# Regrouping the one-hot selector tiles (sort and aggregation) into pairs of steps, a smaller repeated number row, and moving the second payload word to ScalarE

A Trainium2 kernel in raw Bass, reviewed for correctness before it was run.

## The reference

~~~python
import numpy as np
import jax
import jax.numpy as jnp
def _softmax(x, axis=-1):
    return jax.nn.softmax(x, axis=axis)
def _gelu(x):
    return jax.nn.gelu(x, approximate=True)
def _silu(x):
    return jax.nn.silu(x)
def _sigmoid(x):
    return jax.nn.sigmoid(x)
def _layernorm(x, axis=-1, eps=1e-05):
    m = jnp.mean(x, axis=axis, keepdims=True)
    v = jnp.var(x, axis=axis, keepdims=True)
    return (x - m) / jnp.sqrt(v + eps)
def _scatter_add(tgt, idx, src, axis=0):
    return tgt.at[idx].add(src)
def _segment_sum(src, seg, n):
    return jax.ops.segment_sum(src, seg, n)
kernel_name = 'mk_gnn_ffn_d1_gnn_r32_45f451'
def setup_inputs(seed: int=0):
    np.random.seed(seed)
    _w = jnp.asarray
    def _rec_inputs():
        import jax
        import jax.numpy as jnp
        _gk = jax.random.key(seed)
        x = -0.0002117 + 1 * jax.random.normal(jax.random.fold_in(_gk, 1), (3125, 256), jnp.float32)
        src = jax.random.randint(jax.random.fold_in(_gk, 2), (50000,), 0, 3125, jnp.int32)
        dst = jax.random.randint(jax.random.fold_in(_gk, 3), (50000,), 0, 3125, jnp.int32)
        _o = jnp.argsort(dst, stable=True)
        src = src[_o]
        dst = dst[_o]
        edge_weight = jax.random.uniform(jax.random.fold_in(_gk, 12), (50000,), jnp.float32, 0.0, 1)
        return (x, src, dst, edge_weight)
    x, src, dst, edge_weight = _rec_inputs()
    def _L0_gnn_setup():
        import jax, jax.numpy as jnp
        import numpy as np
        N_NODES = 3125
        N_EDGES = 100000
        DIM_IN = 256
        DIM_OUT = 256
        key = jax.random.key(seed)
        ks = jax.random.split(key, 8)
        feat_in = jax.random.normal(ks[0], (N_NODES, DIM_IN), dtype=jnp.float32)
        edge_row = jax.random.randint(ks[1], (N_EDGES,), 0, N_NODES, dtype=jnp.int32)
        edge_col = jax.random.randint(ks[2], (N_EDGES,), 0, N_NODES, dtype=jnp.int32)
        edge_val = jax.random.uniform(ks[3], (N_EDGES,), dtype=jnp.float32)
        s1 = 1.0 / np.sqrt(DIM_IN)
        s2 = 1.0 / np.sqrt(DIM_OUT)
        W1 = jax.random.normal(ks[4], (DIM_IN, DIM_OUT), dtype=jnp.float32) * s1
        b1 = jnp.zeros((DIM_OUT,), dtype=jnp.float32)
        W2 = jax.random.normal(ks[5], (DIM_OUT, DIM_OUT), dtype=jnp.float32) * s2
        b2 = jnp.zeros((DIM_OUT,), dtype=jnp.float32)
        eps = jnp.zeros((1,), dtype=jnp.float32)
        offset = jnp.zeros((DIM_OUT,), dtype=jnp.float32)
        scale = jnp.ones((DIM_OUT,), dtype=jnp.float32)
        return {'feat_in': feat_in, 'edge_row': edge_row, 'edge_col': edge_col, 'edge_val': edge_val, 'W1': W1, 'b1': b1, 'W2': W2, 'b2': b2, 'eps': eps, 'offset': offset, 'scale': scale}
    _L0_gnn_all = _L0_gnn_setup()
    _L0_gnn_in = {k: v for k, v in _L0_gnn_all.items() if k in ('W1', 'b1', 'W2', 'b2', 'eps', 'offset', 'scale')}
    del _L0_gnn_all
    def _L0_ffn_setup():
        import jax, jax.numpy as jnp
        import numpy as np
        TOP_K = 2
        LN_EPS = 1e-05
        key = jax.random.key(seed)
        ks = jax.random.split(key, 8)
        B, S, D, E, H = (16, 1024, 256, 8, 1024)
        x = jax.random.normal(ks[0], (B, S, D), dtype=jnp.float32)
        Wr = jax.random.normal(ks[1], (D, E), dtype=jnp.float32) * 0.1
        br = jnp.zeros((E,), dtype=jnp.float32)
        ln_g = jnp.ones((E, D), dtype=jnp.float32)
        ln_b = jnp.zeros((E, D), dtype=jnp.float32)
        W1 = jax.random.normal(ks[2], (E, D, H), dtype=jnp.float32) * (1.0 / np.sqrt(D))
        b1 = jnp.zeros((E, H), dtype=jnp.float32)
        W2 = jax.random.normal(ks[3], (E, H, D), dtype=jnp.float32) * (1.0 / np.sqrt(H))
        b2 = jnp.zeros((E, D), dtype=jnp.float32)
        return {'x': x, 'Wr': Wr, 'br': br, 'ln_g': ln_g, 'ln_b': ln_b, 'W1': W1, 'b1': b1, 'W2': W2, 'b2': b2}
    _L0_ffn_all = _L0_ffn_setup()
    _L0_ffn_in = {k: v for k, v in _L0_ffn_all.items() if k in ('Wr', 'br', 'ln_g', 'ln_b', 'W1', 'b1', 'W2', 'b2')}
    del _L0_ffn_all
    return {'x': x, 'src': src, 'dst': dst, 'edge_weight': edge_weight, 'L0_gnn_W1': _L0_gnn_in['W1'], 'L0_gnn_b1': _L0_gnn_in['b1'], 'L0_gnn_W2': _L0_gnn_in['W2'], 'L0_gnn_b2': _L0_gnn_in['b2'], 'L0_gnn_eps': _L0_gnn_in['eps'], 'L0_gnn_offset': _L0_gnn_in['offset'], 'L0_gnn_scale': _L0_gnn_in['scale'], 'L0_ffn_Wr': _L0_ffn_in['Wr'], 'L0_ffn_br': _L0_ffn_in['br'], 'L0_ffn_ln_g': _L0_ffn_in['ln_g'], 'L0_ffn_ln_b': _L0_ffn_in['ln_b'], 'L0_ffn_W1': _L0_ffn_in['W1'], 'L0_ffn_b1': _L0_ffn_in['b1'], 'L0_ffn_W2': _L0_ffn_in['W2'], 'L0_ffn_b2': _L0_ffn_in['b2']}
def reference(x, src, dst, edge_weight, L0_gnn_W1, L0_gnn_b1, L0_gnn_W2, L0_gnn_b2, L0_gnn_eps, L0_gnn_offset, L0_gnn_scale, L0_ffn_Wr, L0_ffn_br, L0_ffn_ln_g, L0_ffn_ln_b, L0_ffn_W1, L0_ffn_b1, L0_ffn_W2, L0_ffn_b2):
    import jax
    import jax.numpy as jnp
    def _L0_gnn_ref(feat_in, edge_row, edge_col, edge_val, W1, b1, W2, b2, eps, offset, scale):
        import jax, jax.numpy as jnp
        import numpy as np
        N_NODES = 3125
        N_EDGES = 100000
        DIM_IN = 256
        DIM_OUT = 256
        msg = edge_val[:, None] * feat_in[edge_col]
        aggr = jax.ops.segment_sum(msg, edge_row, num_segments=feat_in.shape[0])
        aggr = aggr + (1.0 + eps) * feat_in
        h = jnp.maximum(aggr @ W1 + b1, 0.0) @ W2 + b2
        h = jnp.maximum(h, 0.0)
        mean = jnp.mean(h, axis=1, keepdims=True)
        var = jnp.var(h, axis=1, keepdims=True) + 1e-10
        return (h - mean) * scale * jax.lax.rsqrt(var) + offset
    def _L0_ffn_ref(x, Wr, br, ln_g, ln_b, W1, b1, W2, b2):
        import jax, jax.numpy as jnp
        import numpy as np
        TOP_K = 2
        LN_EPS = 1e-05
        B, S, D = x.shape
        N = B * S
        xt = x.reshape(N, D)
        logits = xt @ Wr + br
        probs = jax.nn.softmax(logits, axis=-1)
        top_p, top_idx = jax.lax.top_k(probs, TOP_K)
        weights = top_p / top_p.sum(axis=-1, keepdims=True)
        mu = xt.mean(axis=-1, keepdims=True)
        var = ((xt - mu) ** 2).mean(axis=-1, keepdims=True)
        xn = (xt - mu) * jax.lax.rsqrt(var + LN_EPS)
        xe = xn[None, :, :] * ln_g[:, None, :] + ln_b[:, None, :]
        h = jax.nn.gelu(jnp.einsum('end,edh->enh', xe, W1) + b1[:, None, :], approximate=False)
        y = jnp.einsum('enh,ehd->end', h, W2) + b2[:, None, :]
        y_tok = jnp.transpose(y, (1, 0, 2))
        sel = jnp.take_along_axis(y_tok, top_idx[:, :, None], axis=1)
        out = (weights[:, :, None] * sel).sum(axis=1)
        return out.reshape(B, S, D)
    x = x + _L0_gnn_ref(_layernorm(x, axis=-1), src, dst, edge_weight, L0_gnn_W1, L0_gnn_b1, L0_gnn_W2, L0_gnn_b2, L0_gnn_eps, L0_gnn_offset, L0_gnn_scale)
    x = x + _L0_ffn_ref(_layernorm(x, axis=-1)[None], L0_ffn_Wr, L0_ffn_br, L0_ffn_ln_g, L0_ffn_ln_b, L0_ffn_W1, L0_ffn_b1, L0_ffn_W2, L0_ffn_b2)[0]
    return x
_drawn_inputs = setup_inputs
def setup_inputs(seed=0):
    import zlib
    import numpy as np
    out = dict(_drawn_inputs(seed))
    spreads = {'L0_gnn_b1': (0.0, 0.1),
     'L0_gnn_b2': (0.0, 0.1),
     'L0_gnn_offset': (0.0, 0.1),
     'L0_gnn_scale': (1.0, 0.2),
     'L0_ffn_br': (0.0, 0.1),
     'L0_ffn_ln_g': (1.0, 0.2),
     'L0_ffn_ln_b': (0.0, 0.1),
     'L0_ffn_b1': (0.0, 0.1),
     'L0_ffn_b2': (0.0, 0.1)}
    factors = {}
    for name, (base, spread) in spreads.items():
        noise = np.random.default_rng([zlib.crc32(name.encode()), seed]).standard_normal(out[name].shape)
        drawn = base * np.exp(spread * noise) if base else spread * noise
        out[name] = jnp.asarray(drawn.astype(out[name].dtype))
    for name, factor in factors.items():
        out[name] = (out[name] * factor).astype(out[name].dtype)
    return out
~~~

## The kernel before

This version passed the check below.

Parts that the change does not touch are left out, as marked.

~~~python
from contextlib import ExitStack
import numpy as np
import concourse.bass as bass
from concourse import mybir
ALU = mybir.AluOpType
ACT = mybir.ActivationFunctionType
AX_X = mybir.AxisListType.X
F32 = mybir.dt.float32
F16 = mybir.dt.float16
BF16 = mybir.dt.bfloat16
I32 = mybir.dt.int32
U32 = mybir.dt.uint32
P = 128
def moe_gnn_program(nc, x, src, dst, edge_weight, gW1, gb1, gW2, gb2, geps, goffset, gscale,
                    Wr, br, ln_g, ln_b, W1, b1, W2, b2, sum_d):
    N, D = x.shape
    E = src.shape[0]
    NE, _, H = W1.shape
    KC, HC = D // P, H // P
    NT = (N + P - 1) // P
    LAST = N - (NT - 1) * P
    NB = NT
    EC = (E + P - 1) // P
    EFULL = E // P
    EREST = E - EFULL * P
    CH = (80, 104, 104, EC - 288)
    NCH = len(CH)
    HB = 8
    T0 = [sum(CH[:c]) for c in range(NCH)]
    SN = [-(-(C + NB - 1) // HB) * HB for C in CH]
    SB = [sum(SN[:c]) for c in range(NCH)]
    STEPS = sum(SN)
    CMAX = max(CH) + max(CH) % 2
    assert max(SN) <= P and all(t % HB == 0 for t in T0)
    RG = 20
    RING = 32
    LEAD = 2 * HB
    SWB = 3
    LAG = 5
    SR = 2 * HB
    PACK = 4
    KOFF = (NT // 2 + 1) * P
    BIG = float(1 << 20)
    SHIFT = 14
    LOW = 11
    XSCALE = 1024.0
    KTOP = 2
    LN_EPS, GNN_EPS = 1e-5, 1e-10
    RC = KTOP * NT
    FT = (N * KTOP + NE * (P - 1)) // P
    XR = 4
    FT += -FT % XR
    WSCALE = 32.0
    WE = 2 * KC * H
    assert WE == 2 * HC * D
    PREP2 = 3
    LATE = (4, 5, 6, 7, 3)
    G = 5
    assert NT % G == 0
    xl_d = nc.dram_tensor("xl_d", (N, 2 * D), F16, kind="Internal").ap()
    xn_d = nc.dram_tensor("xn_d", (N + P, D), F32, kind="Internal").ap()
    biasrow_d = nc.dram_tensor("biasrow_d", (3, (NE + 1) * D), BF16, kind="Internal").ap()
    with ExitStack() as ctx:
        def sb(name, shape, dt):
            return ctx.enter_context(nc.sbuf_tensor(name, shape, dt))
        def sem(name):
            return ctx.enter_context(nc.semaphore(name))
        bank = [ctx.enter_context(nc.psum_tensor(f"bank{i}", [P, 512], F32)) for i in range(8)]
        Wall = sb("Wall", [P, 2 * NE * WE], F16)
        RA = sb("RA", [P, (NT + 1) * D], F32)
        RB = sb("RB", [P, NT * D], F32)
# ... lines 72 to 80 left out
        x_in = f32view(Wall, w2f, NT * D).rearrange("p (t d) -> p t d", d=D)
        x_parts = f32view(Wall, w2f + NT * D, NT * D).bitcast(F16).rearrange("p (t d) -> p t d", d=2 * D)
        ring = f32view(Wall, 2 * w2f - RING * D, RING * D).bitcast(F16)
        acc = RA[:, :].rearrange("p (t d) -> p t d", d=D)
        h2, xn = acc, acc
        x1 = RB[:, :].rearrange("p (t d) -> p t d", d=D)
        at = w2f + PREP2 * WE // 2
        gw1 = f32view(Wall, at, KC * D).rearrange("p (c n) -> p c n", c=KC)
# ... lines 89 to 95 left out
        for k in range(2):
            e_oh.append(f32view(Wall, at, CMAX * NB // 2).bitcast(F16).rearrange("p (b t) -> p b t", b=NB))
            at += CMAX * NB // 2
        N2 = 32 + NB
        spread_d = []
        for k in range(3):
            spread_d.append(f32view(Wall, at, RG * NB // 2).bitcast(F16)[0:N2, :].rearrange("p (b t) -> p b t", b=NB))
            at += RG * NB // 2
        blk_rep = f32view(Wall, at, RG * NB // 2).bitcast(F16).rearrange("p (b t) -> p b t", b=NB)
        own_rep = f32view(Wall, at + RG * NB // 2, RG * NB // 2).bitcast(F16)[0:N2, :].rearrange("p (b t) -> p b t", b=NB)
        at += RG * NB
        incl, base = (f32view(Wall, at + k * P, P)[0:NB, :] for k in range(2))
        base_i, high_i = (f32view(Wall, at + k * P, P).bitcast(I32)[0:NB, :] for k in range(2, 4))
        at += 4 * P
        base_h = f32view(Wall, at, P // 2).bitcast(F16)[0:N2, :]
        at += P // 2
        unit_h = f32view(Wall, at, P // 2).bitcast(F16)[0:N2, :]
        own_h = f32view(Wall, at + P // 2, P // 2).bitcast(F16)[0:N2, 0:NB]
        at += P
        PAY = 4
        at += at % 2
        pay = [f32view(Wall, at + k * (EC + 1), EC) for k in range(2)]
        pay_h = [w.bitcast(F16).rearrange("p (c two) -> p c two", two=2) for w in pay]
        at += 2 * (EC + 1)
        lane_h, step_h = (f32view(Wall, at + k * (EC + 1) // 2, (EC + 1) // 2).bitcast(F16) for k in range(2))
        at += EC + 1
        lo_hot, hi_hot = (f32view(Wall, at + k * SR * P // 2, SR * P // 2).bitcast(F16)
                          .rearrange("p (s n c) -> p s n c", s=2, c=HB) for k in range(2))
        at += SR * P
        lo_word = f32view(Wall, at, SR * 2 * P).rearrange("p (s k n) -> p s k n", s=SR, k=2)
        at += SR * 2 * P
        pos_f, step_f = (f32view(Wall, at + k * P, P) for k in range(2))
        pos_i, pos_j = (f32view(Wall, at + k * P, P).bitcast(I32) for k in range(2, 4))
        at += 4 * P
        blk_h = f32view(Wall, at, (EC + 1) // 2).bitcast(F16)[:, 0:EC]
        at += (EC + 1) // 2
        blk_i = f32view(Wall, at, EC).bitcast(I32)
        at += EC
        off_zero = f32view(Wall, at, EC)
        at += EC
# ... lines 136 to 139 left out
        at += 4 * P
        sel = f32view(Wall, at, P).bitcast(F16)[0:NB, :]
        at += P
        after = f32view(Wall, at, P).bitcast(F16)[0:NB, :]
        at += P
        row_t = f32view(Wall, at, P)[0:1, :]
        row_i = f32view(Wall, at + P, P)[0:1, :].bitcast(I32)
        at += 2 * P
        small25 = f32view(Wall, at, 64)[0:NB, :]
        at += 64
        assert at <= w2f
        rank_s, first_n, last_n, pairs_n, some_n, ends_n, starts_n, delta_n, shift_n, down_n = (
            small25[:, k:k + 1] for k in range(10))
        first_i, last_i = (small25[:, k:k + 1].bitcast(I32) for k in range(12, 14))
        down_h, delta_h = (small25[:, k:k + 1].bitcast(F16)[:, 0:1] for k in range(14, 16))
        tile_col = f32view(Wall, at, 1)
        w_max = f32view(Wall, at + 1, 2)
        w_top = f32view(Wall, at + 3, 1)[0:1, :]
        w_exp = f32view(Wall, at + 4, 2).bitcast(I32)
        at += 8
        assert at <= w2f
        rec_all = gbuf[:, :, :].rearrange("p a d -> p (a d)")
        rec_i = rec_all[:, 0:EC].bitcast(I32)
        at = EC + 1
        rec_key, rec_w = (rec_all[:, at + k * STEPS // 2:at + (k + 1) * STEPS // 2].bitcast(F16) for k in range(2))
        rec_r = rec_all[:, at + STEPS:at + 2 * STEPS]
        at += 2 * STEPS
        above_big = rec_all[:, at:at + P // 2].bitcast(BF16)
        assert at + P // 2 <= 8 * D
        SWF = SWB * HB * P
        TABF = STEPS + STEPS // PACK
        REPF = HB * P // 2
        XEARLY = (NT * D - SWF - TABF - REPF) // D
        Sw = RB[:, NT * D - SWF:NT * D].bitcast(F16).rearrange("p (s k n c) -> p s k n c", s=SWB, k=2, c=HB)
        rep = RB[:, NT * D - SWF - TABF - REPF:NT * D - SWF - TABF].bitcast(F16).rearrange("p (n c) -> p n c", c=HB)
        blk_tab, slot_tab = (RB[0:1, NT * D - SWF - lo:NT * D - SWF - hi].bitcast(I32) for lo, hi in ((STEPS, 0), (TABF, STEPS)))
        xs = [RA[:, q * D:(q + 1) * D] for q in range(XR)]
        at = XR * D
        xhi, xlo, hhi, hlo, h32, ysb = [], [], [], [], [], []
        for q in range(2):
            for lst, n in ((xhi, D // 2), (xlo, D // 2), (hhi, H // 2), (hlo, H // 2)):
                lst.append(RA[:, at:at + n].bitcast(F16))
                at += n
            h32.append(RA[:, at:at + H])
            at += H
            ysb.append(RA[:, at:at + D])
            at += D
        assert at <= NT * D
        stages = [stage[:, :], f32view(Wall, (NE - 1) * WE // 2, KC * H)]
        def w2_staged(a, load=0):
            return stages[load % 2][:, a * H:(a + 1) * H].rearrange("p (c d) -> p c d", d=D)
        aggT, h1T, xT = ([rec_all[:, (2 * k + q) * D:(2 * k + q + 1) * D] for q in range(2)] for k in range(3))
        ident = sb("ident", [P, P], F32)
        ones = sb("ones", [P, P], F32)
        above = sb("above", [P, P], F32)
        upto = sb("upto", [32, 32], F32)
        iota_i = RA[:, 0:HB * P].bitcast(I32)
        iota_f = sb("iota_f", [P, P], F32)
        iota_h = sb("iota_h", [P, 256], F16)
        tile_at = sb("tile_at", [P, NT], F32)
        part_i = sb("part_i", [P, 1], F32)
        zero_h = sb("zero_h", [P, 256], F16)
        one_h = sb("one_h", [P, 1], F16)
        one_b = sb("one_b", [3, P], BF16)
        w_scale = sb("w_scale", [P, 1], F32)
        w_back = sb("w_back", [P, 1], F32)
        small = sb("small", [P, 4 * P], F32)
        exp_tab = sb("exp_tab", [1, FT // XR], I32)
        exp_row = sb("exp_row", [1, FT + XR + FT // XR], F32)
        biasT = sb("biasT", [P, P], F32)
        b1T = sb("b1T", [P, NE * HC], F32)
        BC = (NE + 1) * D // P
# ... lines 212 to 214 left out
        spare = sb("spare", [P, 1], F32)
        slot_tok = sb("slot_tok", [P, FT], I32)
        slot_gate = sb("slot_gate", [P, FT], F32)
        eps1 = sb("eps1", [P, 1], F32)
# ... lines 219 to 229 left out
        at += 96
        room_i, room_f = small[:, at:at + 33].bitcast(I32), small[:, at + 34:at + 67]
        at += 68
        past = small[0:32, at:at + P].bitcast(F16)
        assert at + P <= 4 * P
        rows_in = stage[:, 0:P]
        e_key, e_idx = (stage[:, (k + 1) * 400:(k + 1) * 400 + EC].bitcast(I32) for k in range(2))
        ew = stage[:, 1200:1200 + EC]
        rt = gbuf[:, :, :].rearrange("p a d -> p (a d)")
# ... lines 239 to 247 left out
        gate = rt[:, 900:900 + 2 * NT].rearrange("p (k t) -> p k t", k=2)
        r_oh = rt[:, 1400:1400 + NE * RC // 2].bitcast(F16)
        r_cum = rt[:, 1600:1600 + NE * RC // 2].bitcast(F16)
        r_pos = rt[:, 0:NE * RC]
        r_posf = rslice(2, RC)
        pos_hi, pos_lo, node_no = (rt[:, 450 + 50 * k:450 + 50 * k + RC] for k in range(3))
        pos_n = rslice(3, RC).bitcast(I32)
        slot_lo = RB[:, :].rearrange("p (c n) -> p c n", n=P)
        slot_hi = RA[:, 0:RC * 2 * FT].rearrange("p (c k n) -> p c k n", k=2, n=FT)
        SCH = RC // 5
        edges_in = sem("edges_in")
# ... lines 259 to 363 left out
        FULL = (NT - 1) * P
        STORES = 16 * 2 * (NT // G + 1)
# ... lines 366 to 387 left out
        CONV = [(e, k, a) for e in range(NE) for k in range(2 if e < PREP2 else 1) for a in range(2)]
        CONV_LOAD = {}
        for e, k, a in CONV:
            CONV_LOAD.setdefault((e, k), len(CONV_LOAD))
        CONV_AT = {6 + (SN[-1] - 12) // 11 * (j // 2) + 5 * (j % 2): j for j in range(len(CONV))}
# ... lines 393 to 395 left out
        LATE_AT = {2 + 4 * j: j for j in range(2 * (len(LATE) - 1))}
        @block.sync
        def _(sp):
# ... lines 399 to 428 left out
            for rows in (xn_d, sum_d):
                for h in range(KC):
                    sp.dma_start(rows[N:N + P, h * P:(h + 1) * P], zrow).then_inc(spare_zeroed, 16)
            sp.wait_ge(xl_stored, 16 * (NT // G + 1))
            sp.wait_ge(acc_set, NT // G)
# ... lines 434 to 463 left out
            for g in range(NT // G):
                if g < len(LATE):
                    sp.wait_ge(w_done, len(CONV) + 2 * g)
                    load_w2(LATE[g], LATE_LOAD(g))
                for rows, dst_d, ready in ((x1, sum_d, x1_done), (xn, xn_d, norm_out)):
                    sp.wait_ge(ready, G * (g + 1))
                    last = g == NT // G - 1
                    full = G - 1 if last else G
                    at = g * G * P
                    sp.dma_start(dst_d[at:at + full * P, :].rearrange("(t p) d -> p t d", p=P),
                                 rows[:, G * g:G * g + full, :]).then_inc(rows_stored, 16)
                    if last:
                        sp.dma_start(dst_d[FULL:N, :], rows[0:LAST, NT - 1, :]).then_inc(rows_stored, 16)
            sp.wait_ge(slot_hi_built, RC // SCH)
            sp.dma_start(b2rows, biasrow_d[:, 0:NE * D]).then_inc(b2_in, 16)
# ... lines 479 to 481 left out
        def _(pool):
# ... lines 483 to 492 left out
            pool.nop().then_inc(const_done, 1)
            link(pool.iota(iota_i[:, 0:256], [[1, 256]], base=0, channel_multiplier=0))
            link(pool.tensor_copy(iota_h[:, :], iota_i[:, 0:256]))
            pool.memset(one_h[:, :], 1.0)
            pool.memset(ones[:, :], 1.0)
            pool.memset(above[:, :], 1.0)
            pool.memset(upto[:, :], 1.0)
            pool.tensor_copy(iota_f[:, :], iota_i[:, 0:P])
            link(pool.memset(ident[:, :], 0.0))
            pool.affine_select(out=ident[:, :], in_=ident[:, :], compare_op=ALU.not_equal, fill=1.0, base=0,
                               pattern=[[-1, P]], channel_multiplier=1)
            pool.affine_select(out=above[:, :], in_=above[:, :], compare_op=ALU.is_ge, fill=0.0, base=-1,
                               pattern=[[1, P]], channel_multiplier=-1)
            link(pool.affine_select(out=upto[:, :], in_=upto[:, :], compare_op=ALU.is_ge, fill=0.0, base=0,
                                    pattern=[[1, 32]], channel_multiplier=-1))
            link(pool.tensor_scalar(above_big[:, :], ident[:, :], BIG, None, ALU.mult))
            link(pool.tensor_tensor(above_big[:, :], above_big[:, :], above[:, :], ALU.add))
            link(pool.iota(iota_i[:, 0:1], [[1, 1]], base=0, channel_multiplier=1))
            link(pool.tensor_copy(part_i[:, :], iota_i[:, 0:1]))
            link(pool.tensor_scalar(down_n, part_i[0:NB, :], -1.0, float(NB), ALU.mult, ALU.add))
            link(pool.tensor_copy(down_h, down_n))
            pool.memset(zero_h[:, :], 0.0)
            link(pool.memset(rows_in, 0.0))
            pool.nop().then_inc(const_done, 1)
            link(pool.iota(iota_i[:, 0:NT], [[1, NT]], base=0, channel_multiplier=0))
            pool.tensor_scalar(tile_at[:, :], iota_i[:, 0:NT], float(P), None, ALU.mult)
            pool.tensor_scalar(spare[:, :], part_i[:, :], float(N + 1), None, ALU.add)
            link(pool.memset(one_b[:, :], 1.0))
            link(pool.memset(unit_h, 0.0))
            link(pool.memset(unit_h[0:NB, :], 1.0))
            link(pool.memset(unit_h[32:N2, :], float(1 << LOW)))
            link(pool.memset(base_h, 0.0))
            link(pool.memset(own_h, 0.0))
            link(pool.tensor_copy(own_h[0:NB, :], ident[0:NB, 0:NB]))
            link(pool.tensor_copy(own_h[32:N2, :], ident[32:N2, 32:N2]))
            pool.nop().then_inc(const_done, 1)
            link(pool.iota(iota_i[:, 0:HB * P], [[1, P], [0, HB]], base=P, channel_multiplier=0))
            link(pool.tensor_copy(rep, iota_i[:, 0:HB * P].rearrange("p (n c) -> p n c", c=HB)))
            pool.nop().then_inc(const_done, 1)
            link(pool.tensor_copy(own_rep, own_h.rearrange("p (b a) -> p b a", a=1).to_broadcast([N2, NB, RG])))
            link(pool.tensor_copy(blk_rep, iota_h[:, 0:NB].rearrange("p (b a) -> p b a", a=1).to_broadcast([P, NB, RG])))
            pool.nop().then_inc(const_done, 1)
            for t in range(NT):
                pool.wait_ge(hi_rows, t + 1)
                pool.tensor_scalar(x_in[:, t, :], x_in[:, t, :], rstd[:, t:t + 1], nmr[:, t:t + 1], ALU.mult, ALU.add
                                   ).then_inc(xl_rows, 1)
                pool.wait_ge(xl_rows, t + 1)
                pool.tensor_tensor(x_parts[:, t, D:2 * D], x_in[:, t, :], x_parts[:, t, 0:D], ALU.subtract).then_inc(xl_done, 1)
            pool.wait_ge(xl_done, NT)
            pool.wait_ge(eps_ready, 1)
            for g in range(NT // G):
                rows = slice(G * g, G * (g + 1))
                pool.tensor_tensor(acc[:, rows, :], x_in[:, rows, :],
                                   eps1[:, 0:1].rearrange("p (a b) -> p a b", a=1).to_broadcast([P, G, D]), ALU.mult).then_inc(acc_set, 1)
            pool.wait_ge(acc_set, NT // G)
            pool.wait_ge(xl_stored, 16 * (NT // G + 1))
            for c in range(NCH):
                pool.wait_ge(recs_taken, c + 1)
                for t in range(T0[c], T0[c] + CH[c]):
                    if t >= RING:
                        of = max(k for k in range(NCH) if T0[k] <= t - RING)
                        k = t - RING - T0[of]
                        pool.wait_ge(agg_mm, SB[of] + (SN[of] if k == CH[of] - 1 else k + NB))
                    pool.indirect_dma_start(
                        out=ring[:, t % RING * 2 * D:(t % RING + 1) * 2 * D], out_offset=None, in_=xl_d,
# ... lines 558 to 560 left out
            for g in range(NT // G):
                pool.wait_ge(x_early, 16)
                if G * (g + 1) > XEARLY:
                    pool.wait_ge(x_late, 32)
                rows = x1[:, G * g:G * (g + 1), :]
                pool.tensor_tensor(rows, rows, gof_bc.rearrange("p (a d) -> p a d", a=1).to_broadcast([P, G, D]),
                                   ALU.add).then_inc(x_shift, 1)
            for t in range(NT):
# ... lines 569 to 573 left out
            for c in range(0, RC, 2):
                pool.tensor_scalar(slot_lo[:, c, :], iota_f[:, :], pos_lo[:, c:c + 1], None, ALU.is_equal
                                   ).then_inc(slot_lo_built, 1)
            pool.wait_ge(slots_ready, 1)
# ... lines 578 to 596 left out
        def _(pe):
# ... lines 598 to 616 left out
            def row_of_codes(c):
                pe.wait_ge(codes_ready, c + 1)
                mm(ranks[0:1, 192:192 + SN[c]], down_h, sel[:, 0:SN[c]], start=True, stop=True)
                mm(ranks[0:1, 320:320 + SN[c]], delta_h, sel[:, 0:SN[c]], start=True, stop=True)
                mm(ranks[0:SN[c], 450:451], sel[:, 0:SN[c]], delta_h, start=True, stop=True).then_inc(code_row, 1)
            def places(c, k):
                n = sum(groups(j) for j in range(c)) + k
# ... lines 624 to 645 left out
            def sort_step(c, k):
                n, s = T0[c] + k, (T0[c] + k) % SR
                pe.wait_ge(words_built, n + 1)
                if n % HB == 0:
                    pe.wait_ge(sort_built, n // HB + 1)
                if c and k == 0:
                    pe.wait_ge(idx_out, c)
                if k == 0:
                    for j in range(PAY):
                        mm(bank[0][:, j * P:j * P + SN[c]], zero_h[:, 0:P], zero_h[:, 0:SN[c]],
                           start=True, stop=False, skip_group_check=True)
                for j in range(PAY):
                    half = lo_word[:, s, j // 2, :].bitcast(F16).rearrange("p (n two) -> p n two", two=2)[:, :, 1 - j % 2]
                    m = mm(bank[0][:, j * P:j * P + SN[c]], half, hi_hot[:, n // HB % 2, 0:SN[c], n % HB],
                           start=False, stop=k == CH[c] - 1, skip_group_check=True)
                m.then_inc(sort_mm, 1)
            def turn_indices(c):
                pe.wait_ge(idx_out, c + 1)
                nc.tensor.transpose(misc[0:SN[c], 0:P], idx_s[:, 0:SN[c]], ident[:, :]).then_inc(idx_turned, 1)
            def indices_by_tile(c):
                pe.wait_ge(idx_back, c + 1)
                mm(misc[:, P:P + CH[c]], idx_t[0:SN[c], :], tile_hot[c % 2][0:SN[c], 0:CH[c]], start=True, stop=True).then_inc(idx_mm, 1)
            words = {}
            def ring_slot(c, i):
                h, k = divmod(SB[c] + i, PACK)
                if k == 0:
# ... lines 672 to 674 left out
                                                  skip_runtime_bounds_check_because="a word holds PACK slots of the ring")
                return (words[h] // RING ** k) % RING * (2 * D)
            def agg_step(c, i):
                n = SB[c] + i
                at = pe.snap(ring_slot(c, i))
                pe.wait_ge(sw_built, n + 1)
                if n >= 3:
                    pe.wait_ge(agg_added, n - 2)
                if i < CH[c]:
                    t = T0[c] + i
                    pe.wait_ge(gathered[t % RING], 16 * (t // RING + 1))
                o = bank[1 + n % 3][:, 0:D]
                high, low = (Sw[:, n // HB % SWB, k, :, n % HB] for k in range(2))
                mm(o, high, ring[:, bass.ds(at, D)], start=True, stop=False)
                mm(o, low, ring[:, bass.ds(at, D)], start=False, stop=False)
                mm(o, high, ring[:, bass.ds(at + D, D)], start=False, stop=True).then_inc(agg_mm, 1)
            def ln_b_product(j):
                e, k, a = CONV[j]
                load = CONV_LOAD[e, k]
                pe.wait_ge(staged[load % 2], 16 * (load // 2 + 1))
                if j:
                    pe.wait_ge(w_done, j)
                for hc in range(HC // 2):
                    for kc in range(KC):
                        w = kc * H + (HC // 2 * a + hc) * P
# ... lines 700 to 724 left out
            for c in range(NCH):
                k = 0
                for i in range(SN[c]):
                    agg_step(c, i)
                    if c + 1 < NCH:
# ... lines 730 to 825 left out
            def down(t, q, ex):
# ... lines 827 to 830 left out
                for hc in range(HC):
# ... lines 832 to 836 left out
                    if hc == HC - 2:
                        last = hlo[q][:, (HC - 1) * P:HC * P]
                        mm(bank[4 + q][:, 0:D], last, Wall[:, bass.ds(ew2 + (HC - 1) * 2 * D, D)], start=False, stop=False)
                    if hc == 0:
                        mm(bank[4 + q][:, 0:D], one_b[:, :], b2rows[:, bass.ds(eb, D)], start=False, stop=False)
# ... lines 842 to 862 left out
        def _(act):
# ... lines 864 to 867 left out
            def rows_high(lo, hi, nth):
                act.wait_ge(xl_scaled, nth)
                for t in range(lo, hi):
                    act.activation(x_parts[:, t, 0:D], x_in[:, t, :], ACT.Identity, bias=nmr[:, t:t + 1], scale=rstd[:, t:t + 1]
                                   ).then_inc(hi_rows, 1)
            root(1, 0, 2 * G)
            rows_high(0, 2 * G, 1)
            act.wait_ge(eps_in, 16)
            act.wait_ge(scale_ready, 1)
            act.activation(eps1[:, :], eps1[:, :], ACT.Copy, bias=1.0).then_inc(act_step, 1)
            act.wait_ge(act_step, 1)
            act.activation(eps1[:, :], eps1[:, :], ACT.Copy, scale=w_scale[:, 0:1]).then_inc(eps_ready, 1)
            def words(n):
                act.wait_ge(hot_built, n // HB + 1)
                act.activation(lo_word[:, n % SR, 0, :], lo_hot[:, n // HB % 2, :, n % HB], ACT.Copy, scale=pay[0][:, n:n + 1]
                               ).then_inc(words_built, 1)
            def sw_low(n):
                act.wait_ge(sw_hi, n // HB + 1)
                act.activation(Sw[:, n // HB % SWB, 1, :, n % HB], Sw[:, n // HB % SWB, 0, :, n % HB], ACT.Copy,
                               scale=rec_r[:, n:n + 1]).then_inc(sw_built, 1)
            for n in range(CH[0]):
                words(n)
                if n == HB - 1:
                    root(2, 2 * G, NT)
                    rows_high(2 * G, NT, 2)
                if n == SR:
                    act.wait_ge(bias_mm, 1)
                    act.activation(biasT[:, :], bank[7][:, 0:P], ACT.Copy).then_inc(bias_mm, 1)
            for n in range(LEAD):
                sw_low(n)
            for c in range(NCH - 1):
                k = 0
                for i in range(SN[c]):
                    while k < CH[c + 1] and sort_tick(c, k) <= i:
                        words(T0[c + 1] + k)
# ... lines 903 to 905 left out
            def w1_high(e, a, load):
                act.wait_ge(staged[load % 2], 16 * (load // 2 + 1))
                if e == NE - 1:
                    assert load % 2 == 0
                    act.wait_ge(w_done, 2 * load)
                act.activation(Wall[:, e * WE + a * H:e * WE + (a + 1) * H], stages[load % 2][:, a * H:(a + 1) * H], ACT.Copy,
                               scale=biasT[:, 64 + KC * e + a:65 + KC * e + a]).then_inc(w_hi, 1)
            def w2_high(e, a, load):
                act.wait_ge(staged[load % 2], 16 * (load // 2 + 1))
                act.activation(w2_part(e, a, 0), w2_staged(a, load), ACT.Copy, scale=WSCALE).then_inc(w_hi, 1)
            act.wait_ge(g_scaled, 1)
            act.wait_ge(recs_taken, NCH)
            for i in range(SN[-1]):
                if SB[-1] + i + LEAD < STEPS:
                    sw_low(SB[-1] + i + LEAD)
# ... lines 921 to 929 left out
            for n in range(-2, NT + 2 * G + 3):
                t = n + 2
                if 0 <= t < NT:
                    act.wait_ge(t_mm, t + 1)
                    if t >= 2:
                        act.wait_ge(h1_mm, t - 1)
                    act.activation(aggT[t % 2], bank[t % 2][:, 0:D], ACT.Copy, scale=w_back[:, 0:1]).then_inc(t_out, 1)
                t = n - 2 * G - 3
                if 0 <= t < NT:
                    act.wait_ge(r_mm, t + 1)
                    if t >= 2:
                        act.wait_ge(lg_mm, t - 1)
                    act.activation(xT[t % 2], bank[5 + t % 2][:, 0:D], ACT.Copy).then_inc(r_out, 1)
                t = n + 1
                if 0 <= t < NT:
# ... lines 945 to 963 left out
            for c in range(RC // SCH):
                act.wait_ge(slot_hi_built, c + 1)
                for col in range(c * SCH, (c + 1) * SCH):
                    k, t = divmod(col, NT)
                    m = act.activation(slot_hi[:, col, 1, :], slot_hi[:, col, 1, :], ACT.Copy, scale=gate[:, k, t:t + 1])
                m.then_inc(slot_gate_built, 1)
            act.wait_ge(h2_mm, NT)
# ... lines 971 to 974 left out
            def x_high(t, q):
                act.wait_ge(ft_mm, 2 + t + 1)
                act.wait_ge(up_mm, 2 * t + 2)
                act.activation(xhi[q], bank[6 + q][:, 0:D], ACT.Copy).then_inc(fx_hi, 1)
            def expert_word(group):
                return act.value_load(exp_tab[0:1, bass.ds(group, 1)], min_val=0, max_val=NE ** (XR + 1) - 1)
# ... lines 981 to 1003 left out
        def _(dve):
# ... lines 1005 to 1018 left out
            def column_hots(c, k):
# ... lines 1020 to 1022 left out
                dve.tensor_tensor(e_oh[c % 2][:, :, cols[0]:cols[-1] + 1], number,
                                  blk_h[:, c0:c0 + n].rearrange("p (a t) -> p a t", a=1).to_broadcast([P, NB, n]),
                                  ALU.is_equal).then_inc(oh_built, 1)
            def totals(c):
                C = CH[c]
# ... lines 1028 to 1030 left out
            def bases(c):
                C = CH[c]
# ... lines 1033 to 1046 left out
            def codes(c):
                C, S = CH[c], SN[c]
# ... lines 1049 to 1063 left out
            def step_table(c):
                C, S = CH[c], SN[c]
# ... lines 1066 to 1172 left out
            link(dve.tensor_copy(w_max[:, 0:1], bank[7][:, 200:201]))
            link(dve.tensor_scalar(w_exp[:, 0:1], w_max[:, 0:1].bitcast(I32), 23, 255, ALU.arith_shift_right, ALU.bitwise_and))
            link(dve.tensor_scalar(w_exp[:, 1:2], w_exp[:, 0:1], -1.0, 268.0, ALU.mult, ALU.add))
            link(dve.tensor_scalar(w_scale[:, :].bitcast(I32), w_exp[:, 1:2], 23, None, ALU.logical_shift_left))
            link(dve.tensor_scalar(w_exp[:, 0:1], w_exp[:, 0:1], -14.0 - 10.0, None, ALU.add))
            link(dve.tensor_scalar(w_back[:, :].bitcast(I32), w_exp[:, 0:1], 23, None, ALU.logical_shift_left))
            dve.nop().then_inc(scale_ready, 1)
            dve.wait_ge(const_done, 4)
# ... lines 1181 to 1196 left out
                if k >= 3:
                    spread(0, k)
                take_places(0, k)
            lanes(0)
            def scaled_coefficients(nth, lo, hi):
                coefficients(nth, lo, hi)
                link(dve.tensor_scalar(rstd[:, lo:hi], rstd[:, lo:hi], XSCALE, None, ALU.mult))
                link(dve.tensor_scalar(nmr[:, lo:hi], nmr[:, lo:hi], XSCALE, None, ALU.mult))
                dve.nop().then_inc(xl_scaled, 1)
            def sort_batch(j, w):
                n, s = j * HB, j % 2
                c = max(k for k in range(NCH) if T0[k] <= n)
                along = lambda a, rows: a[:, n:n + w].rearrange("p (a c) -> p a c", a=1).to_broadcast([P, rows, w])
                if j >= 2:
                    dve.wait_ge(sort_mm, n - HB)
                dve.tensor_tensor(lo_hot[:, s, :, 0:w], rep[:, :, 0:w], along(lane_h, P), ALU.is_equal).then_inc(hot_built, 1)
                dve.wait_ge(hot_built, j + 1)
                dve.tensor_tensor(lo_word[:, n % SR:n % SR + w, 1, :].rearrange("p c n -> p n c"), lo_hot[:, s, :, 0:w],
                                  along(pay[1], P), ALU.mult)
                dve.tensor_tensor(hi_hot[:, s, 0:SN[c], 0:w], rep[:, 0:SN[c], 0:w], along(step_h, SN[c]), ALU.is_equal
                                  ).then_inc(sort_built, 1)
            def records(c):
                S, at = SN[c], slice(SB[c], SB[c] + SN[c])
                dve.wait_ge(sort_mm, T0[c] + CH[c])
                node, high, index, low = (bank[0][:, j * P:j * P + S] for j in range(PAY))
                if c:
                    dve.wait_ge(idx_turned, c)
                dve.tensor_copy(idx_s[:, 0:S], index)
                dve.tensor_copy(rec_w[:, at], high)
                dve.tensor_copy(rec_key[:, at], node)
                link(dve.tensor_copy(step_f[:, 0:S], low))
                dve.nop().then_inc(idx_out, 1)
                link(dve.scalar_tensor_tensor(out=rec_r[:, at], in0=rec_w[:, at], scalar=0.0, in1=rec_w[:, at],
                                              op0=ALU.is_equal, op1=ALU.add))
                link(dve.reciprocal(rec_r[:, at], rec_r[:, at]))
                link(dve.tensor_tensor(rec_r[:, at], rec_r[:, at], step_f[:, 0:S], ALU.mult))
            def indices_back(c):
                dve.wait_ge(idx_turned, c + 1)
                dve.wait_ge(steps_ready, c + 1)
                link(dve.tensor_copy(idx_t[0:SN[c], :], bank[7][0:SN[c], 0:P]))
                dve.nop().then_inc(idx_back, 1)
            def indices(c):
# ... lines 1239 to 1251 left out
                    weight_halves(rest)
                    dve.nop().then_inc(payload_set, 1)
                    dve.wait_ge(const_done, 6)
                if n >= HB:
                    rank_part(1, n - HB)
                if n % HB == 0:
                    sort_batch(n // HB, HB)
            records(0)
            indices_back(0)
            indices(0)
            def sw_batch(j):
                n, s = j * HB, j % SWB
                along = lambda a: a[:, n:n + HB].rearrange("p (a c) -> p a c", a=1).to_broadcast([P, P, HB])
                if j >= SWB:
                    dve.wait_ge(agg_mm, (j - SWB + 1) * HB)
                link(dve.tensor_tensor(Sw[:, s, 0, :, :], rep, along(rec_key), ALU.is_equal))
                dve.tensor_tensor(Sw[:, s, 0, :, :], Sw[:, s, 0, :, :], along(rec_w), ALU.mult).then_inc(sw_hi, 1)
            def rows_of(n):
                return nc.s_assert_within(dve.value_load(blk_tab[0:1, n:n + 1]), min_val=0, max_val=NB * D,
                                          skip_runtime_bounds_check_because="a step's block is one of NB or the one after them")
            def agg_add(n, at):
                dve.wait_ge(agg_mm, n + 1)
                if n:
                    dve.wait_ge(agg_added, n)
                a = RA[:, bass.ds(at, D)]
                dve.tensor_tensor(a, a, bank[1 + n % 3][:, 0:D], ALU.add).then_inc(agg_added, 1)
            def w1_low(j):
                e, k, a = CONV[j]
                dve.wait_ge(w_hi, j + 1)
# ... lines 1281 to 1294 left out
            dve.wait_ge(acc_set, NT // G)
            link(dve.memset(RA[:, NT * D:], 0.0))
            for j in range(LEAD // HB):
                sw_batch(j)
            for c in range(NCH):
                k = 0
                for i in range(SN[c]):
                    if c + 2 < NCH:
                        rank_part(c + 2, i)
# ... lines 1304 to 1338 left out
            nstat = NT
            def row_stats(rows, t):
                dve.bn_stats(stats[:, t, :], rows[:, t, :]).then_inc(stats_done, 1)
            for n in range(NT + G + 1):
                u = n - G
# ... lines 1344 to 1506 left out
_OUT = ((3125, 256), "float32")
_SPARE = 128
def kernel(**inputs):
# ... lines 1510 to 1514 left out
    for name, a in inputs.items():
        a = np.ascontiguousarray(a)
        arrays[f"in_{name}"] = a
        args.append(nc.dram_tensor(f"in_{name}", a.shape, mybir.dt.from_np(a.dtype), kind="ExternalInput").ap())
    out = nc.dram_tensor("out_dram", (_OUT[0][0] + _SPARE, _OUT[0][1]), F32, kind="ExternalOutput").ap()
# ... lines 1520 to 1523 left out
~~~

## The change

The one-hot tiles `lo_hot`, `hi_hot` and `Sw` held eight steps side by side in the innermost dimension, so reading one step meant a stride of eight fp16 elements. They are regrouped as four pairs, `h n c` with `c=2`. One step is then read at a stride of two, while VectorE still builds whole batches of `HB` steps from 16-bit pairs. The repeated number row `rep` shrinks to two copies and is broadcast over the pairs, which frees part of `RB` and lets more of `x` load early. ScalarE now builds both payload words of a step, and the VectorE multiply into `lo_word` goes away.

~~~diff
--- before.py
+++ after.py
@@ -119,9 +119,9 @@
         at += 2 * (EC + 1)
         lane_h, step_h = (f32view(Wall, at + k * (EC + 1) // 2, (EC + 1) // 2).bitcast(F16) for k in range(2))
         at += EC + 1
         lo_hot, hi_hot = (f32view(Wall, at + k * SR * P // 2, SR * P // 2).bitcast(F16)
-                          .rearrange("p (s n c) -> p s n c", s=2, c=HB) for k in range(2))
+                          .rearrange("p (s h n c) -> p s h n c", s=2, h=HB // 2, c=2) for k in range(2))
         at += SR * P
         lo_word = f32view(Wall, at, SR * 2 * P).rearrange("p (s k n) -> p s k n", s=SR, k=2)
         at += SR * 2 * P
         pos_f, step_f = (f32view(Wall, at + k * P, P) for k in range(2))
@@ -167,12 +167,12 @@
         above_big = rec_all[:, at:at + P // 2].bitcast(BF16)
         assert at + P // 2 <= 8 * D
         SWF = SWB * HB * P
         TABF = STEPS + STEPS // PACK
-        REPF = HB * P // 2
+        REPF = P
         XEARLY = (NT * D - SWF - TABF - REPF) // D
-        Sw = RB[:, NT * D - SWF:NT * D].bitcast(F16).rearrange("p (s k n c) -> p s k n c", s=SWB, k=2, c=HB)
-        rep = RB[:, NT * D - SWF - TABF - REPF:NT * D - SWF - TABF].bitcast(F16).rearrange("p (n c) -> p n c", c=HB)
+        Sw = RB[:, NT * D - SWF:NT * D].bitcast(F16).rearrange("p (s k h n c) -> p s k h n c", s=SWB, k=2, h=HB // 2, c=2)
+        rep = RB[:, NT * D - SWF - TABF - REPF:NT * D - SWF - TABF].bitcast(F16).rearrange("p (n c) -> p n c", c=2)
         blk_tab, slot_tab = (RB[0:1, NT * D - SWF - lo:NT * D - SWF - hi].bitcast(I32) for lo, hi in ((STEPS, 0), (TABF, STEPS)))
         xs = [RA[:, q * D:(q + 1) * D] for q in range(XR)]
         at = XR * D
         xhi, xlo, hhi, hlo, h32, ysb = [], [], [], [], [], []
@@ -192,9 +192,9 @@
         ident = sb("ident", [P, P], F32)
         ones = sb("ones", [P, P], F32)
         above = sb("above", [P, P], F32)
         upto = sb("upto", [32, 32], F32)
-        iota_i = RA[:, 0:HB * P].bitcast(I32)
+        iota_i = RA[:, 0:2 * P].bitcast(I32)
         iota_f = sb("iota_f", [P, P], F32)
         iota_h = sb("iota_h", [P, 256], F16)
         tile_at = sb("tile_at", [P, NT], F32)
         part_i = sb("part_i", [P, 1], F32)
@@ -525,10 +525,10 @@
             link(pool.memset(own_h, 0.0))
             link(pool.tensor_copy(own_h[0:NB, :], ident[0:NB, 0:NB]))
             link(pool.tensor_copy(own_h[32:N2, :], ident[32:N2, 32:N2]))
             pool.nop().then_inc(const_done, 1)
-            link(pool.iota(iota_i[:, 0:HB * P], [[1, P], [0, HB]], base=P, channel_multiplier=0))
-            link(pool.tensor_copy(rep, iota_i[:, 0:HB * P].rearrange("p (n c) -> p n c", c=HB)))
+            link(pool.iota(iota_i[:, 0:2 * P], [[1, P], [0, 2]], base=P, channel_multiplier=0))
+            link(pool.tensor_copy(rep, iota_i[:, 0:2 * P].rearrange("p (n c) -> p n c", c=2)))
             pool.nop().then_inc(const_done, 1)
             link(pool.tensor_copy(own_rep, own_h.rearrange("p (b a) -> p b a", a=1).to_broadcast([N2, NB, RG])))
             link(pool.tensor_copy(blk_rep, iota_h[:, 0:NB].rearrange("p (b a) -> p b a", a=1).to_broadcast([P, NB, RG])))
             pool.nop().then_inc(const_done, 1)
@@ -655,9 +655,9 @@
                         mm(bank[0][:, j * P:j * P + SN[c]], zero_h[:, 0:P], zero_h[:, 0:SN[c]],
                            start=True, stop=False, skip_group_check=True)
                 for j in range(PAY):
                     half = lo_word[:, s, j // 2, :].bitcast(F16).rearrange("p (n two) -> p n two", two=2)[:, :, 1 - j % 2]
-                    m = mm(bank[0][:, j * P:j * P + SN[c]], half, hi_hot[:, n // HB % 2, 0:SN[c], n % HB],
+                    m = mm(bank[0][:, j * P:j * P + SN[c]], half, hi_hot[:, n // HB % 2, n % HB // 2, 0:SN[c], n % 2],
                            start=False, stop=k == CH[c] - 1, skip_group_check=True)
                 m.then_inc(sort_mm, 1)
             def turn_indices(c):
                 pe.wait_ge(idx_out, c + 1)
@@ -683,9 +683,9 @@
                 if i < CH[c]:
                     t = T0[c] + i
                     pe.wait_ge(gathered[t % RING], 16 * (t // RING + 1))
                 o = bank[1 + n % 3][:, 0:D]
-                high, low = (Sw[:, n // HB % SWB, k, :, n % HB] for k in range(2))
+                high, low = (Sw[:, n // HB % SWB, k, n % HB // 2, :, n % 2] for k in range(2))
                 mm(o, high, ring[:, bass.ds(at, D)], start=True, stop=False)
                 mm(o, low, ring[:, bass.ds(at, D)], start=False, stop=False)
                 mm(o, high, ring[:, bass.ds(at + D, D)], start=False, stop=True).then_inc(agg_mm, 1)
             def ln_b_product(j):
@@ -878,13 +878,15 @@
             act.wait_ge(act_step, 1)
             act.activation(eps1[:, :], eps1[:, :], ACT.Copy, scale=w_scale[:, 0:1]).then_inc(eps_ready, 1)
             def words(n):
                 act.wait_ge(hot_built, n // HB + 1)
-                act.activation(lo_word[:, n % SR, 0, :], lo_hot[:, n // HB % 2, :, n % HB], ACT.Copy, scale=pay[0][:, n:n + 1]
-                               ).then_inc(words_built, 1)
+                for k in range(2):
+                    last = act.activation(lo_word[:, n % SR, k, :], lo_hot[:, n // HB % 2, n % HB // 2, :, n % 2], ACT.Copy, scale=pay[k][:, n:n + 1])
+                last.then_inc(words_built, 1)
             def sw_low(n):
                 act.wait_ge(sw_hi, n // HB + 1)
-                act.activation(Sw[:, n // HB % SWB, 1, :, n % HB], Sw[:, n // HB % SWB, 0, :, n % HB], ACT.Copy,
+                high, low = (Sw[:, n // HB % SWB, k, n % HB // 2, :, n % 2] for k in range(2))
+                act.activation(low, high, ACT.Copy,
                                scale=rec_r[:, n:n + 1]).then_inc(sw_built, 1)
             for n in range(CH[0]):
                 words(n)
                 if n == HB - 1:
@@ -1205,16 +1207,16 @@
                 dve.nop().then_inc(xl_scaled, 1)
             def sort_batch(j, w):
                 n, s = j * HB, j % 2
                 c = max(k for k in range(NCH) if T0[k] <= n)
-                along = lambda a, rows: a[:, n:n + w].rearrange("p (a c) -> p a c", a=1).to_broadcast([P, rows, w])
+                h = (w + 1) // 2
+                number = lambda rows: rep[:, 0:rows, :].rearrange("p (a n) c -> p a n c", a=1).to_broadcast([P, h, rows, 2])
+                along = lambda a, rows: (a[:, n:n + 2 * h].rearrange("p (h a c) -> p h a c", a=1, c=2)
+                                         .to_broadcast([P, h, rows, 2]))
                 if j >= 2:
                     dve.wait_ge(sort_mm, n - HB)
-                dve.tensor_tensor(lo_hot[:, s, :, 0:w], rep[:, :, 0:w], along(lane_h, P), ALU.is_equal).then_inc(hot_built, 1)
-                dve.wait_ge(hot_built, j + 1)
-                dve.tensor_tensor(lo_word[:, n % SR:n % SR + w, 1, :].rearrange("p c n -> p n c"), lo_hot[:, s, :, 0:w],
-                                  along(pay[1], P), ALU.mult)
-                dve.tensor_tensor(hi_hot[:, s, 0:SN[c], 0:w], rep[:, 0:SN[c], 0:w], along(step_h, SN[c]), ALU.is_equal
+                dve.tensor_tensor(lo_hot[:, s, 0:h, :, :], number(P), along(lane_h, P), ALU.is_equal).then_inc(hot_built, 1)
+                dve.tensor_tensor(hi_hot[:, s, 0:h, 0:SN[c], :], number(SN[c]), along(step_h, SN[c]), ALU.is_equal
                                   ).then_inc(sort_built, 1)
             def records(c):
                 S, at = SN[c], slice(SB[c], SB[c] + SN[c])
                 dve.wait_ge(sort_mm, T0[c] + CH[c])
@@ -1260,13 +1262,16 @@
             indices_back(0)
             indices(0)
             def sw_batch(j):
                 n, s = j * HB, j % SWB
-                along = lambda a: a[:, n:n + HB].rearrange("p (a c) -> p a c", a=1).to_broadcast([P, P, HB])
+                number = rep.rearrange("p (a n) c -> p a n c", a=1).to_broadcast([P, HB // 2, P, 2])
+                along = lambda a: (a[:, n:n + HB].rearrange("p (h a c) -> p h a c", a=1, c=2)
+                                   .to_broadcast([P, HB // 2, P, 2]))
                 if j >= SWB:
                     dve.wait_ge(agg_mm, (j - SWB + 1) * HB)
-                link(dve.tensor_tensor(Sw[:, s, 0, :, :], rep, along(rec_key), ALU.is_equal))
-                dve.tensor_tensor(Sw[:, s, 0, :, :], Sw[:, s, 0, :, :], along(rec_w), ALU.mult).then_inc(sw_hi, 1)
+                high = Sw[:, s, 0, :, :, :]
+                link(dve.tensor_tensor(high, number, along(rec_key), ALU.is_equal))
+                dve.tensor_tensor(high, high, along(rec_w), ALU.mult).then_inc(sw_hi, 1)
             def rows_of(n):
                 return nc.s_assert_within(dve.value_load(blk_tab[0:1, n:n + 1]), min_val=0, max_val=NB * D,
                                           skip_runtime_bounds_check_because="a step's block is one of NB or the one after them")
             def agg_add(n, at):
~~~

## The check

The check is the build for the chip, then a run in the instruction-level simulator with its race detector on. The run must end, and the outputs must be finite and agree with the reference within bounds. The ways it can end:

A. it passes
B. a data race: two accesses to the same memory (SBUF, PSUM or DRAM) that nothing orders, a PSUM bank conflict among them
C. a semaphore race: a wait that different increments can meet, or an increment or clear that is not ordered with a wait and can change what the wait sees
D. deadlock or hang: instructions wait on each other for ever, whether the build finds the cycle, the simulator stops, or the run times out
E. NaN or inf turns up in an output or on the way
F. wrong values: finite, but they differ from the reference by more than the check allows
G. a read of memory that was never written or still holds another tile's data, or an access out of bounds
H. the build refuses the kernel: no space, an operand or instruction that the hardware rules do not allow, or a check of the builder such as low-precision accumulation
I. the chip stops the program with an error

## The review, before the run

Sizes: `EC` = 391, `CH` = (80, 104, 104, 103), `SN` = (104, 128, 128, 128), `STEPS` = 488, `HB` = 8, `SR` = 16.

**Index mapping: safe.** Element (h, c) of a batch is step n0 + 2h + c. The readers use `n % HB // 2` and `n % 2`, and every `T0` is a multiple of 8. `sort_step`, `agg_step`, `words` and `sw_low` all follow this. Sizes close: 2·4·128·2 = 2048 fp16 for each hot tile, 3·2·4·128·2 = 6144 for `Sw`, 256 for `rep`.

**Operand shapes: safe.** The VectorE operands are [P, h, rows, 2], with steps (0, 2, 1) for `number` and (2, 0, 1) for `along`. That is three free dimensions. The Trainium skill's page on DVE scalar operands gives the tensor-tensor layout as three 3-D patterns, so they fit.

**`lo_word`, now written only by ScalarE: safe.**
- Both halves are written before `last.then_inc(words_built, 1)`. PE waits for `words_built` at n + 1, with one increment per step as before.
- Signalling only on the last of several in-order instructions is already done for `slot_gate_built`.
- Slot n % 16 is reused after step n − 16. ScalarE waits for `hot_built`. VectorE raised it for batch j only after `dve.wait_ge(sort_mm, n - HB)`, where n is the batch start, so every matmul through batch j − 2 is done.

**`lo_hot` and `hi_hot`, two slots: safe.** The same `sort_mm` wait covers ScalarE's read through `words_built`, and PE's read of `hi_hot` directly. The removed `dve.wait_ge(hot_built, j + 1)` protected only the VectorE multiply that is gone.

**`pay[1]`, newly read by ScalarE: safe.** The old VectorE multiply read it with no wait after the `lo_hot` build except that self-wait. Anything that made it ready therefore precedes the `hot_built` increment in VectorE's stream. `pay[0]` already reached ScalarE this way. Later overwrites by `w1_high` come behind ScalarE's `act.wait_ge(recs_taken, NCH)`, which follows every step's sort, and the shown `w1_low` waits for `w_hi`.

**Numerics: safe.** The operation is fp32 1.0 × word or 0 × word, the form already used for `pay[0]`. Two fp16 halves survive an exact multiply.

**`rep` and `XEARLY`: safe where visible.** `REPF` falls from 512 to 128, so `rep` occupies 2590–2718 and the tables start at 2718. `XEARLY` rises from 8 to 10, ending at 2560 < 2590. Pool's test `G * (g + 1) > XEARLY` is 10 > 10 for g = 1, so the late wait is skipped exactly where the early load covers tiles 5–9. The load itself is not shown; it has to use the same constant.

**`iota_i`: safe.** Every visible use is at most 256 columns. The pattern `[[1, P], [0, 2]]` gives each number twice.

**`Sw`: safe.** The three slots, the `agg_mm` wait and the `sw_hi`/`sw_built` pair are unchanged. `rec_key` and `rec_w` have 488 columns, a multiple of 8.

**Least trusted: the odd last batch.** Chunk 3 ends with seven steps, n = 384..390. Now h = 4 and `a[:, n:n + 2 * h]` reads columns 384..391 of `lane_h` and `step_h`. Both are 392 fp16 wide, so the read is in bounds, but only 391 columns carry edges. The code of `lanes` is not shown, and column 391 may never be written; the simulator then holds NaN there.

Its effect can be traced. `ALU.is_equal` turns NaN into 0, which lands at h = 3, c = 1. Step 390 reads h = 3, c = 0, and there is no step 391, so neither ScalarE nor PE reads that column. `pay` is only 391 wide, but it is now read one column at a time for n ≤ 390. The outputs cannot change. The only danger is a simulator that objects to the NaN operand itself.

**Deadlock: none added.** No new wait appears and one is removed.

Chances: A 0.63, B 0.06, C 0.01, D 0.02, E 0.12, F 0.04, G 0.08, H 0.04, I 0.00.

Forecast: A.

## The result

The version read memory that it had not written, or went out of bounds.

~~~text
RuntimeError: Attempt to read data for sbuf tensor Wall (id: 6) accessed memory that's partially uninitialized
~~~

## The repair

A later version passed the same check. Against the failing version:

~~~diff
--- before.py
+++ after.py
@@ -113,18 +113,19 @@
         own_h = f32view(Wall, at + P // 2, P // 2).bitcast(F16)[0:N2, 0:NB]
         at += P
         PAY = 4
         at += at % 2
         pay = [f32view(Wall, at + k * (EC + 1), EC) for k in range(2)]
         pay_h = [w.bitcast(F16).rearrange("p (c two) -> p c two", two=2) for w in pay]
         at += 2 * (EC + 1)
         lane_h, step_h = (f32view(Wall, at + k * (EC + 1) // 2, (EC + 1) // 2).bitcast(F16) for k in range(2))
         at += EC + 1
+        assert EC % 2 == 1
         lo_hot, hi_hot = (f32view(Wall, at + k * SR * P // 2, SR * P // 2).bitcast(F16)
                           .rearrange("p (s h n c) -> p s h n c", s=2, h=HB // 2, c=2) for k in range(2))
         at += SR * P
         lo_word = f32view(Wall, at, SR * 2 * P).rearrange("p (s k n) -> p s k n", s=SR, k=2)
         at += SR * 2 * P
         pos_f, step_f = (f32view(Wall, at + k * P, P) for k in range(2))
         pos_i, pos_j = (f32view(Wall, at + k * P, P).bitcast(I32) for k in range(2, 4))
         at += 4 * P
         blk_h = f32view(Wall, at, (EC + 1) // 2).bitcast(F16)[:, 0:EC]
@@ -522,18 +523,20 @@
             link(pool.memset(unit_h[0:NB, :], 1.0))
             link(pool.memset(unit_h[32:N2, :], float(1 << LOW)))
             link(pool.memset(base_h, 0.0))
             link(pool.memset(own_h, 0.0))
             link(pool.tensor_copy(own_h[0:NB, :], ident[0:NB, 0:NB]))
             link(pool.tensor_copy(own_h[32:N2, :], ident[32:N2, 32:N2]))
             pool.nop().then_inc(const_done, 1)
             link(pool.iota(iota_i[:, 0:2 * P], [[1, P], [0, 2]], base=P, channel_multiplier=0))
             link(pool.tensor_copy(rep, iota_i[:, 0:2 * P].rearrange("p (n c) -> p n c", c=2)))
+            pool.memset(lane_h[:, EC:], 0.0)
+            link(pool.memset(step_h[:, EC:], 0.0))
             pool.nop().then_inc(const_done, 1)
             link(pool.tensor_copy(own_rep, own_h.rearrange("p (b a) -> p b a", a=1).to_broadcast([N2, NB, RG])))
             link(pool.tensor_copy(blk_rep, iota_h[:, 0:NB].rearrange("p (b a) -> p b a", a=1).to_broadcast([P, NB, RG])))
             pool.nop().then_inc(const_done, 1)
             for t in range(NT):
                 pool.wait_ge(hi_rows, t + 1)
                 pool.tensor_scalar(x_in[:, t, :], x_in[:, t, :], rstd[:, t:t + 1], nmr[:, t:t + 1], ALU.mult, ALU.add
                                    ).then_inc(xl_rows, 1)
                 pool.wait_ge(xl_rows, t + 1)
~~~

## Which parts matter

Each of these was run through the same check:

- only the part of the repair at lines 122 to 122 (from `lo_hot, hi_hot = (f32view(Wall, at + k * SR * P // 2, SR * P // 2).bit`) of the failing version: read memory that it had not written, or went out of bounds, as before
- only the part of the repair at lines 531 to 531 (from `pool.nop().then_inc(const_done, 1)`) of the failing version: passed the check

## Why

**The fault.** The new `sort_batch` rounds a batch up to whole pairs of steps and reads the rounded width from its operands:

`h = (w + 1) // 2`

`along = lambda a, rows: (a[:, n:n + 2 * h]...`

The old form read `a[:, n:n + w]`, exactly the steps that exist.

**The arithmetic.** There are 50000 edges, so `EC` is 391. The chunks are 80, 104, 104 and 103 steps. The first three are multiples of `HB` = 8. The last starts at step 288, and 103 = 12·8 + 7, so its final batch starts at n = 384 with seven steps. The call that passes this width is among the lines left out, but the chunk sizes leave only seven.

With w = 7, h is 4, and `along` reads columns 384 to 391. The old code read 384 to 390.

`lane_h` and `step_h` each take `(EC + 1) // 2` = 196 fp32 words, which is 392 fp16 columns. Column 391 is therefore inside the allocation, but only as padding: it belongs to no step. Nothing in the old version read it in this place, and the change adds a reader without adding a writer.

**The message.** Both rows are views of `Wall`, the tensor that the message names. It says "partially uninitialized", which fits seven written columns and one unwritten column in each partition. The first instruction of that batch to use such an operand is the `lo_hot` compare on `lane_h`. The `hi_hot` compare on `step_h` follows it. The message does not name the instruction.

**The repair.** The part that decides is on Pool, before the `const_done` increment that follows the build of `rep`:

`pool.memset(lane_h[:, EC:], 0.0)`

`link(pool.memset(step_h[:, EC:], 0.0))`

Run alone, these two lines pass the check. They write column 391 of both rows. They sit in front of the same `pool.nop().then_inc(const_done, 1)` that publishes `rep`, which `sort_batch` already reads, and `link` makes Pool wait for both memsets before that nop, so VectorE needs no new wait. The race detector accepted the ordering.

The other part, `assert EC % 2 == 1`, fails as before when run alone. It emits no instruction. It records that exactly one spare column exists, which is what makes `[:, EC:]` a real slice.

**Cure or silence.** The memsets make the operand fully defined, so they cure the uninitialised read. They do not change any result that is used. `rep` holds numbers from 128 upward (`base=P`), so a zero matches none and the extra column of the one-hot tile becomes all zeros. No step reads that column in either version: step 390 sits at h = 3, c = 0, and step 391 does not exist.

The rest of the change is not involved. The pair layout, the smaller `rep`, the larger `XEARLY`, and the second payload word on ScalarE all stand unchanged in the version that passes.

**Not settled.** No run cleared only one of the two rows and the message names neither, so that both had an unwritten column is inferred from their identical layout. Reading a narrower last pair instead of clearing the padding was not run.

## On a chip

By the printed code, no harm is expected on a chip: whatever bytes lay in column 391, `ALU.is_equal` would write the result to h = 3, c = 1 of the last batch, which neither `words` nor `sort_step` reads. Only the checker objects here. This rests on the kernel's index arithmetic, and nothing was run on a chip.

## The review in hindsight

The review named the cause and chose another letter. Under "Least trusted: the odd last batch" it gave n = 384..390, h = 4, columns 384..391, and said that column 391 "may never be written". That is the fault exactly.

The review then wrote "The outputs cannot change. The only danger is a simulator that objects to the NaN operand itself." The first sentence holds; the second comes close, but the simulator objected to the read of unwritten memory, not to a NaN. What also went wrong is the weight given to that danger. The dataflow argument answers whether values differ. The check also judges the read itself, letter G is about reads, and G was left at 0.08.

The review also gave E 0.12, more than G. E does cover a NaN on the way, but the simulator stopped at the read of unwritten memory, which is what G names.

`lanes` is left out, so a writer of column 391 could not be ruled out. The shown lines still leaned one way. The neighbouring per-step rows `pay`, `blk_h` and `off_zero` are cut to `EC`. The old slice `n:n + w` stopped at column 390, so this reader had never needed the pad. The diff has a new reader of it and no new memset. Those three facts did not prove G, but they called for far more than 0.08.

The other checks (slot reuse, `words_built` counts, `XEARLY`, the `rep` size) agree with the repaired version, which keeps all of them and passes.

## What to carry to other kernels

When a change rounds a width up to pairs or groups, work out the last partial trip and list every source column that the wider read adds. For each added column find the line that writes it, because being inside the allocation is not enough. A value that no later step uses can still fail the check, since the simulator refuses the read itself. Clearing the padding once, ahead of an increment the reader already relies on, was enough here.
